# A change to a kernel

A Trainium2 kernel in raw Bass for eight cores. Each change is traced through the code before it is run; then its result is given, and at the end why.

## The inputs

From the reference program:

~~~python
kernel_name = 'mk_seq_preln_d1_jaxref_2048_92a719'
~~~

The reference program's inputs, by name, type and shape, before any split over the cores:

~~~text
L0_attn_x: float32 [8, 2048, 2048]
L0_attn_Wq: float32 [2048, 2048]
L0_attn_Wk: float32 [2048, 512]
L0_attn_Wv: float32 [2048, 512]
L0_attn_Wproj: float32 [2048, 2048]
L0_attn_q_gain: float32 [16]
L0_attn_q_A: float32 [2048, 16]
L0_attn_q_B: float32 [16, 2048]
L0_attn_k_A: float32 [2048, 16]
L0_attn_k_B: float32 [16, 512]
L0_attn_v_A: float32 [2048, 16]
L0_attn_v_B: float32 [16, 512]
L0_attn_p_A: float32 [2048, 16]
L0_attn_p_B: float32 [16, 2048]
L0_ffn_W_up: float32 [8192, 2048]
L0_ffn_W_gate: float32 [8192, 2048]
L0_ffn_W_down: float32 [2048, 8192]
~~~

## The kernel

This version passes the check below. Parts that the changes do not touch are left out, as marked.

~~~python
import numpy as np
from contextlib import ExitStack
import concourse.bass as bass
import concourse.mybir as mybir
from concourse.bass_utils import run_bass_kernel_spmd
F32 = mybir.dt.float32
BF16 = mybir.dt.bfloat16
I32 = mybir.dt.int32
AF = mybir.ActivationFunctionType
ALU = mybir.AluOpType
AX = mybir.AxisListType
B, T, D = 8, 2048, 2048
H, HKV, HD = 16, 4, 128
KV = HKV * HD
RANK = 16
DE = 8192
NT = T // 128
ND = D // 128
EPS_LN = 1e-5
EPS_RMS = float(np.finfo(np.float32).eps)
GAIN_MAX = 5.0
ENGS = ("sync", "gpsimd", "tensor", "vector", "scalar")
MAIN = {"tensor": "pe", "vector": "dv", "scalar": "ac", "gpsimd": "po"}
class Ctx:
    def __init__(self, handles):
        self.ops = {e: [] for e in ENGS}
        self.cnt = {}
        self.h = handles
        self.met = {}
    def new_sem(self, make, *names):
        for name in names:
            if name not in self.h:
                self.h[name] = make(name)
            self.cnt[name] = 0
    def wait(self, eng, *tokens):
        for tok in tokens:
            if tok is None:
                continue
            sem, tgt = tok
            assert 0 < tgt <= self.cnt[sem]
            if self.met.get((eng, sem), 0) >= tgt:
                continue
            self.met[eng, sem] = tgt
            h = self.h[sem]
            self.ops[eng].append(lambda e, h=h, tgt=tgt: e.wait_ge(h, tgt))
    def op(self, eng, fn, sem=None, inc=True):
        if not inc:
            self.ops[eng].append(fn)
            return None
        sem = sem or MAIN[eng]
        h = self.h[sem]
        self.cnt[sem] += 1
        self.ops[eng].append(lambda e, fn=fn, h=h: fn(e).then_inc(h, 1))
        return sem, self.cnt[sem]
    def dma(self, eng, sem, out, in_):
        h = self.h[sem]
        self.cnt[sem] += 16
        self.ops[eng].append(
            lambda e, o=out, i=in_, h=h: e.dma_start(
                out=o() if callable(o) else o, in_=i).then_inc(h, 16))
        return sem, self.cnt[sem]
    def now(self, sem):
        return (sem, self.cnt[sem]) if self.cnt[sem] else None
    def barrier(self):
        for eng in ENGS:
            self.wait(eng, *[self.now(s) for s in self.cnt if s not in ("gp", "gd")])
def make_consts():
    inv_freq = (1.0 / (np.float32(10000.0) **
                       (np.arange(0, 64, 2, dtype=np.float32) / np.float32(64.0))))
    freqs = np.arange(T, dtype=np.float32)[:, None] * inv_freq[None, :]
    def tiles(a):
        return np.ascontiguousarray(
            a.astype(np.float32).reshape(NT, 128, 32).transpose(1, 0, 2).reshape(128, 512))
# ... lines 74 to 79 left out
def build_program():
    nc = bass.Bass("TRN2", target_bir_lowering=False)
    C = make_consts()
    def inp(name, shape):
        return nc.dram_tensor(name, shape, F32, kind="ExternalInput").ap()
# ... lines 85 to 98 left out
    outT = nc.dram_tensor("outT", [D, T], F32, kind="ExternalOutput").ap()
    y_dram = nc.dram_tensor("y_scr", [4, 128, 16, 512], BF16, kind="Internal").ap()
    acc_d = nc.dram_tensor("acc_scr", [D, T], F32, kind="Internal").ap()
# ... lines 102 to 109 left out
    with ExitStack() as outer:
        def tensor(stack, make, name, shape, dt):
            if name not in made:
                made[name] = stack.enter_context(make(name, shape, dt))
            return made[name]
        def emit(general):
            ctx = Ctx(sems)
            ctx.new_sem(lambda n: outer.enter_context(nc.semaphore(n)),
# ... lines 118 to 126 left out
            def sbo(name, shape, dt):
                return tensor(outer, nc.sbuf_tensor, name, shape, dt)
# ... lines 129 to 152 left out
            def abs_load(slots, sems, frees):
                n = piece_next[0]
                if n >= len(pieces):
                    return
                piece_next[0] += 1
                mi, src, col = pieces[n]
                s = n % len(slots)
                wait("sync", frees[s])
                ld = dma("sync", sems[s], slots[s], src)
                pend.append((slots[s], col, ld, s))
            def abs_sum(eng, slots, sems, frees):
                buf, col, ld, s = pend.pop(0)
                wait(eng, ld)
                if eng == "scalar":
                    frees[s] = op("scalar", lambda e: e.activation(
                        buf, buf, AF.Abs, accum_out=pacc[:, col:col + 1]))
                else:
                    frees[s] = op("vector", lambda e: e.tensor_reduce(
                        pacc[:, col:col + 1], buf, AX.X, ALU.add, apply_absolute_value=True))
                abs_load(slots, sems, frees)
            frs = ExitStack()
            def sb(name, shape, dt):
                return tensor(frs, nc.sbuf_tensor, name, shape, dt)
            NCH = 12
# ... lines 177 to 197 left out
            NV = NT + 1
            vf_h = sb("vf", [128, NV * 128], F32)
            vf = vf_h[:].rearrange("p (t c) -> p t c", t=NV)
            wv = sb("wv", [128, NV], F32)
            NP_ = 8
            pr_h = sb("pring", [128, NP_ * 512], BF16)
            pr = [pr_h[:, i * 512:(i + 1) * 512] for i in range(NP_)]
            ss = sb("ss", [128, 8], F32)
            lss = sb("lss", [128, 8], F32)
            mq = sb("mq", [128, 8], F32)
            gv = sb("gv", [128, 20], F32)
            rden = sb("rden", [128, 4], F32)
            c1 = sb("c1", [128, 8], F32)
            t1s = [sb("t1a", [128, 4, 128], F32), sb("t1b", [128, 4, 128], F32)]
            ybs = [sb("yb0", [128, 4, 128], BF16), sb("yb1", [128, 4, 128], BF16),
                   sb("yb2", [128, 4, 128], BF16),
                   ya_h[:].rearrange("p (h c) -> p h c", h=4)]
            yst = [sb("yst0", [128, 4, 512], BF16), sb("yst1", [128, 4, 512], BF16)]
            pw_h = sb("pw", [128, 3 * 1024], F32)
            pw = [pw_h[:, i * 1024:(i + 1) * 1024] for i in range(3)]
            aq_h = sb("aq", [128, 1024], BF16)
            aq = aq_h[:, 0:768].rearrange("p (d r) -> p d r", d=ND)
            keep = sb("keep", [128, 128], BF16)
            neg = sb("neg", [128, 128], BF16)
            negt = sb("negt", [128, 128], BF16)
            dsh = aq_h[:].bitcast(F32).rearrange("p (h c) -> p h c", h=4)
            mx = sb("mx", [128, 20], F32)
            gn = sb("gn", [1, 16], F32)
            gflag = sb("gflag", [1, 2], I32)
# ... lines 227 to 231 left out
            G = tensor(frs, nc.psum_tensor, "gps", [128, 1536], F32)
            S = tensor(frs, nc.psum_tensor, "sps", [128, 1536], F32)
            Y = tensor(frs, nc.psum_tensor, "yps", [128, 1024], F32)
            TB = S[:, 1024:1536]
# ... lines 236 to 239 left out
            def rbank(i):
                return S[:, i * 512:(i + 1) * 512] if i < 3 else G[:, 1024:1536]
            def rbank_bf(i):
                return rbank(i).bitcast(BF16)
# ... lines 244 to 251 left out
            def load_w(g, c):
                i = (8 * g + c) % NCH
                wait("gpsimd", w_free[i])
                w_tok[g, c] = dma("gpsimd", "wc%d" % i, wch[i].rearrange("p d n -> p (d n)"),
                                  w_qkv[g, c])
# ... lines 257 to 260 left out
            def load_b(g):
                s = g % 2
                wait("gpsimd", zb, bm_free[s])
                dma("gpsimd", "bm%d" % s, bm[s][0:16, 0:512], b_q[:, g * 512:(g + 1) * 512])
                dma("gpsimd", "bm%d" % s, bm[s][16:32, 512:640], b_k[:, g * 128:(g + 1) * 128])
                bm_tok[g] = dma("gpsimd", "bm%d" % s, bm[s][32:48, 640:768],
                                b_v[:, g * 128:(g + 1) * 128])
# ... lines 268 to 293 left out
            TO = [0, 1, 2, 3, 15, 4, 14, 5, 13, 6, 12, 7, 11, 8, 10, 9]
# ... lines 295 to 317 left out
            def unit_banks(g, t):
                u = g * NT + TO.index(t)
                return (2 * u) % 3, (2 * u + 1) % 3
# ... lines 321 to 345 left out
            def unit_sq_q(g, t):
                bq, bk = unit_banks(g, t)
                wait("scalar", unit_tok[g, t, 0], sq_free)
                op("scalar", lambda e: e.activation(sq[:, 0:512], G[:, bq * 512:(bq + 1) * 512],
                                                    AF.Square))
            def unit_sq_k(g, t):
                bq, bk = unit_banks(g, t)
                vt = (g * NT + TO.index(t)) % NV
                assert vf_owner.get(vt) in y_posted
                vf_owner[vt] = g, t
                gk = G[:, bk * 512:bk * 512 + 256]
                wait("scalar", unit_tok[g, t, 1])
                unit_ready[g, t] = op("scalar", lambda e: e.activation(sq[:, 512:768], gk,
                                                                       AF.Square))
                wait("scalar", vf_free[vt])
                vf_tok[g, t] = op("scalar", lambda e: e.activation(
                    vf[:, vt, :], gk[:, 128:256], AF.Copy))
            def unit_ss(g, t):
                nonlocal sq_free, lss_free
                vt = (g * NT + TO.index(t)) % NV
                wait("vector", unit_ready[g, t], lss_free, mq_free)
                sq_free = op("vector", lambda e: e.reduce_sum(
                    ss[:, 0:6], sq[:].rearrange("p (h c) -> p h c", h=6), axis=AX.X))
                wait("vector", sq_free)
                m = op("vector", lambda e: e.tensor_scalar(ss[:, 6:7], ss[:, 5:6], 1e-24, None,
                                                           ALU.max))
                wait("vector", m, vf_free[vt])
                wv_tok[g, t] = op("vector", lambda e: e.reciprocal(wv[:, vt:vt + 1], ss[:, 6:7]))
                lss_free = wv_tok[g, t]
            def unit_ln(g, t):
                wait("scalar", sq_free, mq_free)
                a = op("scalar", lambda e: e.activation(lss[:, 0:5], ss[:, 0:5], AF.Ln,
                                                        bias=epsc[:, 1:2], scale=1.0))
                wait("scalar", a)
                unit_ready[g, t] = op("scalar", lambda e: e.activation(
                    lss[:, 0:5], lss[:, 0:5], AF.Exp, bias=0.0, scale=-0.5))
# ... lines 382 to 404 left out
            def unit_rot(g, t):
# ... lines 406 to 412 left out
                wait("gpsimd", cs2, qnd)
                wait("gpsimd", rab_free)
                op("gpsimd", lambda e: e.tensor_tensor(
                    ra.rearrange("p h (a c) -> p h a c", a=2), q4, cb, ALU.mult))
# ... lines 417 to 429 left out
            def unit_transpose(g, t, i, free):
                s = TO.index(t) % 2
                assert g == 0 or q_read[t] == g - 1
                out = rbank_bf(i)
                wait("tensor", cst, free, *unit_ready[g, t])
                for h in range(5):
                    tp = op("tensor", lambda e, h=h: e.transpose(
                        out[:, h * 128:(h + 1) * 128], qb[s][:, h, :], id_bf[:]))
                qb_free[s] = unit_end[0] = unit_ready[g, t] = tp
            def unit_evict(g, t, i):
                src = rbank_bf(i)
                wait("vector", unit_ready[g, t], qT_free[t], kv_free[g % 2])
                qT_tok[g, t] = op("vector", lambda e: e.tensor_copy(qT[:, t, :], src[:, 0:512]))
                kT_tok[g, t] = op("vector", lambda e: e.tensor_copy(
                    kT[g % 2][:, t * 128:(t + 1) * 128], src[:, 512:640]))
                return kT_tok[g, t]
# ... lines 446 to 449 left out
            def ln_load(j):
                s = j % 2
                wait("sync", x_free[s])
                rows = slice(TO[j] * 128, (TO[j] + 1) * 128)
                if s == 0:
                    ld = dma("sync", "xs0", xs[0], xb[rows, :])
                else:
                    dma("sync", "xs1", xs[1], xb[rows, 0:1024])
                    ld = dma("sync", "xs1", xs1b, xb[rows, 1024:2048])
                xl_tok[j] = ld
            def ln_halves(j):
                return ([xs[0][:, 0:1024], xs[0][:, 1024:2048]], [xs[1], xs1b])[j % 2]
            def ln_stats(j):
                halves = ln_halves(j)
                wait("vector", xl_tok[j], ln_mv[0])
                for k in range(4):
                    m = op("vector", lambda e, k=k: e.bn_stats(
                        st6[:, k, :], halves[k // 2][:, (k % 2) * 512:(k % 2 + 1) * 512]))
                wait("vector", m, ln_mv[1])
                return op("vector", lambda e: e.bn_aggr(mv[:, 0:2], st6[:]))
            def ln_rstd(m):
                wait("scalar", m)
                a = op("scalar", lambda e: e.activation(mv[:, 2:3], mv[:, 1:2], AF.Ln,
                                                        bias=epsc[:, 0:1], scale=1.0))
                wait("scalar", a)
                return op("scalar", lambda e: e.activation(mv[:, 3:4], mv[:, 2:3], AF.Exp,
                                                           bias=0.0, scale=-0.5))
            def ln_shift(a):
                wait("vector", a)
                ln_mv[0] = op("vector", lambda e: e.scalar_tensor_tensor(
                    mv[:, 4:5], mv[:, 0:1], -1.0, mv[:, 3:4], ALU.mult, ALU.mult))
            def ln_norm(j):
                s = j % 2
                halves = ln_halves(j)
                wait("scalar", ln_mv[0], xnb_free[s], xl_tok[j])
                for k in range(2):
                    a = op("scalar", lambda e, k=k: e.activation(
                        xnb[s][:, k * 1024:(k + 1) * 1024], halves[k], AF.Identity,
                        bias=mv[:, 4:5], scale=mv[:, 3:4]))
                ln_mv[1] = x_free[s] = a
                return a
# ... lines 491 to 508 left out
            def ln_lowrank(j, toks):
                nonlocal t_free
                js = slice(TO[j] * 128, (TO[j] + 1) * 128)
                wait("tensor", *toks)
                wait("tensor", t_free)
                for dt in range(ND):
                    tp = op("tensor", lambda e, dt=dt: e.matmul(
                        TB[0:48, 0:128], aq[:, dt, :], slabA[:, dt, js],
                        start=(dt == 0), stop=(dt == ND - 1)), inc=(dt == ND - 1))
                wait("vector", tp)
                t_free = xat_tok[TO[j]] = op("vector", lambda e: e.tensor_copy(
                    xat[:, js], TB[0:48, 0:128]))
# ... lines 521 to 567 left out
            NPAIR = len(pairs)
            PER = NPAIR // HKV
            LAG = 4
            ABS_A = 216
            W_LATE = 5
            def yts0():
                return made["xreg"][:, 0:4096].bitcast(BF16)
            def attention(general):
# ... lines 576 to 597 left out
                def turn():
                    ring.append(ring.pop(0))
                    return ring[-1]
                def due(queue, n):
                    for i, (slot, fn) in enumerate(queue):
                        if slot <= n:
                            queue.pop(i)
                            fn(n)
                            return True
                    return False
                def shift(n):
                    g, qt, _, _, _ = pairs[n]
                    bank = rbank(bank_of[n])
                    nch = qt // 4 + 1
                    wait("tensor", r_free[bank_of[n]], qT_tok[g, qt],
                         *[kT_tok[g, k] for k in range(qt + 1)])
                    last = ctx.now("gd")
# ... lines 615 to 640 left out
                def scores(n):
# ... lines 642 to 645 left out
                    bank = rbank(i)
                    wait("tensor", r_free[i], qT_tok[g, qt], kT_tok[g, kt], kT_tok[g, qt])
                    if general:
                        op("tensor", lambda e: e.matmul(
# ... lines 650 to 662 left out
                def soft(n):
                    g, qt, kt, first, last = pairs[n]
                    p = pr[n % NP_]
                    wait("scalar", s_tok[n], p_free[n % NP_])
                    a = op("scalar", lambda e: e.activation(
                        p, rbank(bank_of[n]), AF.Exp))
# ... lines 669 to 675 left out
                def weigh(n, slot):
# ... lines 677 to 681 left out
                    if first:
                        wait("tensor", y_free[y])
                    p = pr[n % NP_]
                    for h in range(4):
# ... lines 686 to 695 left out
                def y_place():
                    return len(y_of) % 2 if len(ring) == 4 else 0
                def y_start(g, qt, tp, slot):
# ... lines 699 to 702 left out
                    t1 = t1s[u % 2]
                    wait("vector", tp, *y_free)
                    m = op("vector", lambda e: e.reciprocal(
                        rden[:].rearrange("p (b h) -> p b h", b=2), Yv[y][:, :, :, 128]))
# ... lines 707 to 714 left out
                def late(slot, k):
                    return 2 * k if slot >= PER * (HKV - 1) else k
                def tm_read(slot):
                    for tile in open_tiles:
                        if tile[5] is y_reduce:
                            tile[1](slot)
                def y_product(tile, slot):
                    nonlocal tm_free
                    tm_read(slot)
                    g, qt, m = tile[2:5]
                    u = g * NT + TO.index(qt)
                    vb = vf[:, u % NV, :].unsqueeze(1).to_broadcast([128, 4, 128])
                    wait("gpsimd", m, vf_tok[g, qt], tm_free, rab_free)
                    tile[4] = op("gpsimd", lambda e: e.tensor_tensor(tm, t1s[u % 2][:], vb,
                                                                     ALU.mult))
                    tile[0] = slot + late(slot, 1)
                    tile[1] = lambda n: y_reduce(tile, n)
                    tile[5] = y_reduce
                def y_reduce(tile, slot):
# ... lines 734 to 737 left out
                    wait("vector", m, c_free[u % 2])
                    tm_free = rab_free = m = op("vector", lambda e: e.reduce_sum(c, tm,
                                                                                 axis=AX.X))
                    wait("vector", m, wv_tok[g, qt])
# ... lines 742 to 746 left out
                def y_finish(tile, slot):
                    nonlocal rab_free
                    g, qt, m = tile[2:5]
                    u = g * NT + TO.index(qt)
                    pos = u % 4
                    tm_read(slot)
                    if pos in yb_held:
                        yb_held[pos](slot)
                    y_posted.add((g, qt))
                    c = c1[:, u % 2 * 4:u % 2 * 4 + 4].unsqueeze(2).to_broadcast([128, 4, 128])
                    vb = vf[:, u % NV, :].unsqueeze(1).to_broadcast([128, 4, 128])
                    wait("gpsimd", m, rab_free)
                    m = op("gpsimd", lambda e: e.tensor_tensor(tm, vb, c, ALU.mult))
                    c_free[u % 2] = vf_free[u % NV] = m
                    wait("gpsimd", m, rd.get(pos))
                    m = op("gpsimd", lambda e: e.tensor_tensor(ybs[pos][:] if pos < 3 else ybs[pos],
                                                               t1s[u % 2][:], tm, ALU.add))
                    rab_free = t1_free[u % 2] = m
                    assert open_tiles.pop(0) is tile
                    def transpose(n):
                        if yb_held.get(pos) is transpose:
                            y_transpose(g, qt, m)
                    yb_held[pos] = transpose
                    for_bank.append((slot + late(slot, 3), transpose))
                def y_transpose(g, qt, yb_tok):
                    pos = (g * NT + TO.index(qt)) % 4
                    yb_held.pop(pos)
                    yb = ybs[pos]
                    i = turn()
                    out = rbank_bf(i)
                    wait("tensor", r_free[i], yb_tok)
                    for h in range(4):
                        tp = op("tensor", lambda e, h=h: e.transpose(
                            out[:, h * 128:(h + 1) * 128], yb[:, h, :], id_bf[:]))
                    rd[pos] = tp
                    next_slot.append(lambda: y_evict(g, qt, i, tp))
                def y_evict(g, qt, i, tp):
                    b, r = divmod(qt, 4)
                    k = (0, 0, 1, 1)[b]
                    wait("scalar", tp, ys_free[k], ys_first[0])
                    r_free[i] = op("scalar", lambda e: e.activation(
                        yst[k][:, :, r * 128:(r + 1) * 128],
                        rbank_bf(i)[:, 0:512].rearrange("p (h c) -> p h c", h=4), AF.Copy))
                    done = ys_done[b] = ys_done.get(b, 0) + 1
                    if done % 4 == 0:
                        wait("sync", r_free[i])
                        ys_free[k] = ys_tok[b] = dma(
                            "sync", "ys%d" % k, y_dram[b][:, 4 * g:4 * g + 4, :], yst[k][:])
                def place_unit(g, t):
                    i = turn()
                    unit_transpose(g, t, i, r_free[i])
                    def evict():
                        r_free[i] = unit_evict(g, t, i)
                    next_slot.append(evict)
                def unit_steps(g, t, part):
                    def do_qk(n):
                        unit_qk(g, t)
                        if (g, t) == (HKV - 1, TO[-1]):
                            ring.insert(0, 3)
                            r_free[3] = g_free[2]
                            y_free[1] = mq_read[0]
                        for_pool.append((n + 1, do_rot))
                    def do_rot(n):
                        tm_read(n)
                        unit_rot(g, t)
                        for_bank.append((n + 5, lambda m: place_unit(g, t)))
                    def do_ln(n):
                        unit_ln(g, t)
                        for_dve.insert(0, (n + 1, do_qk))
                    def do_ss(n):
                        unit_ss(g, t)
                        for_act.insert(0, (n + 1, do_ln))
                    def do_sq_k(n):
                        unit_sq_k(g, t)
                        for_dve.insert(0, (n + 1, do_ss))
                    if part == 0:
                        for_act.append((0, lambda n: unit_sq_q(g, t)))
                    else:
                        for_act.append((0, do_sq_k))
                def units():
                    for g in range(1, HKV):
                        for t in TO:
                            part = 0
                            for w in unit_mms(g, t):
                                if w:
                                    yield w
                                else:
                                    unit_steps(g, t, part)
                                    part += 1
                def tile_step(n, step):
                    for tile in open_tiles:
                        if tile[0] <= n and tile[5] is step:
                            tile[1](n)
                            return True
                    return False
                stream = units()
                done_mm, n_abs, n_av, bank_slot = 0, 0, 0, 0
                pw_args = (pw, ("pw0", "pw1", "pw2"), pw_free)
                for _ in range(3):
                    abs_load(*pw_args)
                UNIT_W = NT * 51
                n = -1
                while n < NPAIR or n_av < NPAIR or for_dve or for_bank or open_tiles or next_slot:
                    n += 1
                    g, r = divmod(n, PER)
                    if r == 0 and g < HKV - 1:
                        for c in range(8):
                            if (g + 1, c) not in w_tok:
                                load_w(g + 1, c)
                        load_b(g + 1)
                    if r == W_LATE and g + 2 < HKV:
                        for c in range(NCH - 8):
                            load_w(g + 2, c)
                    while next_slot:
                        next_slot.pop(0)()
                    if n < NPAIR:
                        scores(n)
                    if n >= bank_slot and due(for_bank, n):
                        bank_slot = n + 2
                    if g < HKV - 1:
                        want = UNIT_W * g + max(0, min(
                            UNIT_W, (r - W_LATE + 1) * UNIT_W // (PER - W_LATE)))
                        while done_mm < want:
                            done_mm += next(stream)
                    if g == HKV - 1:
                        for _ in stream:
                            pass
                    if n < NPAIR:
                        soft(n)
                    due(for_pool, n) or tile_step(n, y_finish) or tile_step(n, y_product)
# ... lines 877 to 883 left out
                    lag = 0
                    if n < NPAIR:
                        lag = (n * ABS_A // (3 * PER) if g < HKV - 1 else
                               ABS_A + (r + 1) * (256 - ABS_A) // PER) - n_abs
                    if not due(for_act, n) and lag > 0 and (g < HKV - 1 or lag > 2):
                        abs_sum("scalar", *pw_args)
                        n_abs += 1
                        lag -= 1
                    step = due(for_dve, n) or tile_step(n, y_reduce)
                    if lag > 0 and (not step or lag > 3):
                        abs_sum("vector", *pw_args)
                        n_abs += 1
# ... lines 896 to 898 left out
                    if n == PER * (HKV - 1) + 2:
                        wait("gpsimd", gemm_end[HKV - 1])
                        for i in range(16):
                            dma("gpsimd", "wp%d" % (i // 4), slabA_h[:, i * 2048:(i + 1) * 2048],
                                w_p[i])
                    if n == PER * (HKV - 1) + 90:
                        wait("sync", unit_end[0], ys_tok[0], kv_free[0])
                        yl_tok[0] = dma("sync", "yl0", yts0,
                                        y_dram[0].rearrange("p i t -> p (i t)"))
                while pend:
                    abs_sum("vector", *pw_args)
                assert not for_act and not for_pool and piece_next[0] == 256
                return [rab_free, p_free[(NPAIR - 1) % NP_], *ys_free, *pw_free,
                        *y_free, *r_free]
            start_at = {e: len(ctx.ops[e]) for e in ENGS}
            front_end = attention(general)
            end_at = {e: len(ctx.ops[e]) for e in ENGS}
            counts = {k: v for k, v in ctx.cnt.items() if k not in ("gp", "gd")}
            frs.close()
            def sk(name, shape, dt):
                return tensor(outer, nc.sbuf_tensor, name, shape, dt)
            slabB_h = sk("slabB", [128, ND * T], BF16)
            slabB = slabB_h[:].rearrange("p (s dt t) -> p s dt t", s=4, dt=ND)
            X = sk("xreg", [128, 18432], F32)
            ps = tensor(outer, nc.psum_tensor, "accps", [128, 4096], F32)
            def bank(i):
                return ps[:, i * 512:(i + 1) * 512]
            def xf(kb, n):
                return X[:, kb * 256:kb * 256 + n]
            def xh(kb, n):
                return X[:, kb * 256:kb * 256 + n // 2].bitcast(BF16)
            NB = 4
            PB = [0, 3, 1, 2]
# ... lines 932 to 937 left out
            accS, accQ = xf(68, 512), xf(70, 512)
            TBANK = [1, 2, 4, 5, 6]
            def xm(s, i):
                return places[(4 * s + i // 4) % 5][:, (i % 4) * 512:(i % 4 + 1) * 512]
            add_tok, apply_tok, sum_tok, sq_tok = {}, {}, {}, {}
            blk_end = [None] * NB
            stat_tok, rstd_tok, m2_free = [None] * NB, [None] * NB, [None] * NB
            xl_tok, xo_tok, mm_tok = {}, {}, {}
            tmp_free = [None, None]
            ya_bank_free = [None]
            ya_tok = [None]
            def load_y(s):
                wait("sync", *front_end)
                if s >= 2:
                    wait("sync", blk_end[s - 2])
                yl_tok[s] = dma("sync", "yl%d" % (s % 2), yts[s % 2]
                                .rearrange("p i t -> p (i t)"),
                                y_dram[PB[s]].rearrange("p i t -> p (i t)"))
            def load_x(s, g):
                n = 4 * s + g
                if n >= 5:
                    o, h = divmod(n - 5, 4)
                    wait("sync", apply_tok[o, 4 * h + 3], xo_tok[o, h], sq_tok[o, 4 * h + 3],
                         sum_tok[o, 4 * h + 3])
                wait("sync", *front_end)
                xl_tok[s, g] = dma(
                    "sync", "xl%d" % (n % 5), places[n % 5].rearrange("p (i t) -> p i t", i=4),
                    xT[g * 512:(g + 1) * 512, PB[s] * 512:(PB[s] + 1) * 512]
                    .rearrange("(i p) t -> p i t", p=128))
            def lowrank_y(s):
                wait("tensor", pab, yl_tok[s], ya_bank_free[0])
                for k in range(ND):
                    tp = op("tensor", lambda e, k=k: e.matmul(
                        bank(0)[0:48, :], pa[:, k, :], yts[s % 2][:, k, :],
                        start=(k == 0), stop=(k == ND - 1)), inc=(k == ND - 1))
                wait("scalar", tp, blk_end[s - 1] if s else None)
                ya_tok[0] = ya_bank_free[0] = op("scalar", lambda e: e.activation(
                    ya, bank(0)[0:48, :], AF.Copy))
            def proj_mm(s, i):
                n = s * ND + i
                bk = bank(TBANK[n % 5])
                if n >= 5:
                    wait("tensor", add_tok[divmod(n - 5, ND)])
                wait("tensor", ("wp%d" % (i // 4), 64), yl_tok[s])
                for k in range(ND):
                    op("tensor", lambda e, k=k: e.matmul(
                        bk, wpj[:, i, k, :], yts[s % 2][:, k, :],
                        start=(k == 0), stop=False), inc=False)
                wait("tensor", ya_tok[0])
                r = 32 * (i // 8)
                mm_tok[s, i] = op("tensor", lambda e: e.matmul(
                    bk, pb[r:r + 16, (i % 8) * 128:(i % 8 + 1) * 128], ya[r:r + 16, :],
                    start=False, stop=True))
                if i == ND - 1:
                    blk_end[s] = mm_tok[s, i]
            def proj_post(s, i):
                bk = bank(TBANK[(s * ND + i) % 5])
                g = i // 4
                x = xm(s, i)
                wait("vector", xl_tok[s, g], mm_tok[s, i])
                m = add_tok[s, i] = op("vector", lambda e: e.tensor_tensor(x, bk, x, ALU.add))
                wait("scalar", m)
                wait("gpsimd", m)
                if i == 0:
                    if s >= 1:
                        wait("scalar", stat_tok[s - 1])
                    a = op("scalar", lambda e: e.activation(accQ, x, AF.Square))
                else:
                    wait("scalar", sum_tok[s, i - 2] if i >= 3 else
                         (sum_tok[s - 1, ND - 1] if s else None))
                    a = op("scalar", lambda e: e.activation(sqs[i % 2], x, AF.Square))
                sq_tok[s, i] = a
                p = None
                if i == 1:
                    if s >= 1:
                        wait("gpsimd", stat_tok[s - 1], m2_free[s - 1])
                    p = op("gpsimd", lambda e: e.tensor_tensor(accS, xm(s, 0), x, ALU.add))
                elif i >= 2:
                    wait("gpsimd", sum_tok[s, i - 1])
                    p = op("gpsimd", lambda e: e.tensor_tensor(accS, accS, x, ALU.add))
                if i >= 1:
                    wait("gpsimd", a)
                    p = op("gpsimd", lambda e: e.tensor_tensor(accQ, accQ, sqs[i % 2], ALU.add))
                sum_tok[s, i] = p
                if i % 4 == 3:
                    wait("sync", m)
                    c = PB[s] * 512
                    xo_tok[s, g] = dma(
                        "sync", "xo%d" % ((4 * s + g) % 5),
                        acc_d[g * 512:(g + 1) * 512, c:c + 512]
                        .rearrange("(i p) t -> p i t", p=128),
                        places[(4 * s + g) % 5].rearrange("p (i t) -> p i t", i=4))
            def temps(s):
                if s < NB - 1:
                    return [late[:, 0:512], late[:, 512:1024]], late[:, 1024:1536]
                return sqs, accS
            def stats(s):
                m2 = temps(s)[1]
                wait("tensor", sum_tok[s, ND - 1], sq_tok[s, ND - 1], jm_set)
                wait("tensor", apply_tok[s - 1, ND - 1] if s else None, *front_end)
                s1 = op("tensor", lambda e: e.matmul(
                    bank(3), jm_f[:], accS, start=True, stop=True))
                stat_tok[s] = op("tensor", lambda e: e.matmul(
                    bank(7), jm_f[:], accQ, start=True, stop=True))
                wait("scalar", s1, *front_end)
                a = op("scalar", lambda e: e.activation(m2, bank(3), AF.Square))
                wait("vector", a, stat_tok[s])
                m = op("vector", lambda e: e.tensor_tensor(m2, bank(7), m2, ALU.subtract))
                wait("scalar", m)
                a = op("scalar", lambda e: e.activation(m2, m2, AF.Ln, bias=epsc[:, 0:1],
                                                        scale=1.0))
                wait("scalar", a)
                rstd_tok[s] = m2_free[s] = op("scalar", lambda e: e.activation(
                    bank(7), m2, AF.Exp, bias=0.0, scale=-0.5))
            def apply(s, i):
                tp = temps(s)[0][i % 2]
                wait("vector", rstd_tok[s], sum_tok[s, ND - 1], tmp_free[i % 2],
                     blk_end[s] if s == NB - 1 else None)
                m = op("vector", lambda e: e.tensor_tensor(tp, xm(s, i), bank(3), ALU.subtract))
                wait("vector", m)
                tmp_free[i % 2] = apply_tok[s, i] = op("vector", lambda e: e.tensor_tensor(
                    slabB[:, s, i, :], tp, bank(7), ALU.mult))
# ... lines 1060 to 1077 left out
            SA, SB, SC = xf(0, 2048), xf(16, 2048), xf(32, 2048)
# ... lines 1079 to 1081 left out
            NC, CE = 4, 16
# ... lines 1083 to 1089 left out
            NPAN = len(panels)
            MI = {"down": 0, "up": 1, "gate": 2}
# ... lines 1092 to 1100 left out
            def panel_src(k):
                kind, c, j = panels[k]
                if kind == "up":
                    return w_up[c * CE + j]
                if kind == "gate":
                    return w_gate[c * CE + j]
                return w_down[c * ND + j]
            def place(k):
                return 0 if k < 3 else (k - 2) % 3
            def load_panel(k):
                s = place(k)
                if k == 0:
                    wait("sync", blk_end[2])
                elif k < 3:
                    wait("sync", quant_tok[k - 1])
                elif k == 3:
                    wait("sync", blk_end[3])
                elif k == 4:
                    wait("sync", apply_tok[3, 15], xo_tok[3, 3])
                else:
                    wait("sync", quant_tok[k - 3])
                load_tok[k] = dma("sync", "ld%d" % s, (SA, SB, SC)[s], panel_src(k))
            def quant(k):
                src, t = (SA, SB, SC)[place(k)], tern[k % 3]
                mi = MI[panels[k][0]]
                wait("vector", load_tok[k])
                if k < 2:
                    wait("vector", blk_end[2])
                elif k == 2:
                    wait("vector", blk_end[3])
                else:
                    wait("vector", pan_tok[k - 3][3])
                m = op("vector", lambda e: e.tensor_scalar(
                    t, src, scl[:, 8 + mi:9 + mi], None, ALU.is_lt))
                wait("vector", m)
                quant_tok[k] = op("vector", lambda e: e.scalar_tensor_tensor(
                    t, src, scl[:, 4 + mi:5 + mi], t, ALU.is_gt, ALU.subtract))
            def load_acc(c, d):
                n = c * ND + d
                s = n % 3
                wait("gpsimd", *acc_free[s])
                if c >= 1:
                    wait("gpsimd", as_tok[n - ND])
                al_tok[n] = dma("gpsimd", "al%d" % s, accs[s], acc_d[d * 128:(d + 1) * 128, :])
            def mm_panel(k, tcs=(0, 1, 2, 3), before=()):
                kind, c, j = panels[k]
                s = k % 3
                st_ = (k % 2) * 4
                wait("tensor", quant_tok[k])
                for tc in tcs:
                    if k >= 2:
                        wait("tensor", evict[k - 2][tc])
                    elif st_ + tc in TBANK:
                        n = TBANK.index(st_ + tc)
                        wait("tensor", add_tok[3, 11 + (n - 59) % 5])
                    if tc == 3:
                        wait("tensor", *before)
                    for dt in range(16):
                        if kind == "down" and j == 0 and dt == 15:
                            wait("tensor", hid_last[tc])
                        mov = hid[:, dt, tc * 512:(tc + 1) * 512] if kind == "down" else \
                            slabB[:, tc, dt, :]
                        pan_tok[k][tc] = op("tensor", lambda e, tc=tc, dt=dt, mov=mov: e.matmul(
                            bank(st_ + tc), tern[s][:, dt * 128:(dt + 1) * 128], mov,
                            start=(dt == 0), stop=(dt == 15)), inc=(dt == 15))
            def evict_panel(k, tcs=(0, 1, 2, 3)):
                kind, c, j = panels[k]
                st_ = (k % 2) * 4
                for tc in tcs:
                    cs = slice(tc * 512, (tc + 1) * 512)
                    ds = slice(PB[tc] * 512, (PB[tc] + 1) * 512)
                    if kind == "up":
                        wait("scalar", pan_tok[k][tc], silu_used[tc])
                        evict[k][tc] = op("scalar", lambda e, tc=tc, cs=cs: e.activation(
                            silu[:, cs], bank(st_ + tc), AF.Silu, scale=scl[:, 1:2]))
                    elif kind == "gate":
                        wait("vector", pan_tok[k][tc], evict[k - 1][tc])
                        evict[k][tc] = op("vector", lambda e, tc=tc, cs=cs: e.tensor_tensor(
                            hid[:, j, cs], silu[:, cs], bank(st_ + tc), ALU.mult))
                        silu_used[tc] = hid_last[tc] = evict[k][tc]
                    else:
                        n = c * ND + j
                        a = n % 3
                        if tc == 0:
                            wait("vector", al_tok[n])
                        wait("vector", pan_tok[k][tc])
                        evict[k][tc] = op("vector", lambda e, tc=tc, ds=ds:
                                          e.scalar_tensor_tensor(
                                              accs[a][:, ds], bank(st_ + tc), scl[:, 12:13],
                                              accs[a][:, ds], ALU.mult, ALU.add))
                if kind == "down":
                    n = c * ND + j
                    a = n % 3
                    dst = outT if c == NC - 1 else acc_d
                    wait("gpsimd", evict[k][3])
                    as_tok[n] = dma("gpsimd", "as%d" % a, dst[j * 128:(j + 1) * 128, :], accs[a])
                    acc_free[a] = [as_tok[n]]
                    if n + 2 < NC * ND:
                        load_acc(*divmod(n + 2, ND))
            down_next = [0]
            down_pend = []
            def down_load():
                i = down_next[0]
                down_next[0] += 1
                s = i % 3
                wait("sync", *acc_free[s])
                down_pend.append((i, s, dma("sync", "pw%d" % s, accs[s], w_down[i])))
            def down_sum():
                i, s, ld = down_pend.pop(0)
                wait("scalar", ld)
                a = op("scalar", lambda e: e.activation(accs[s], accs[s], AF.Abs,
                                                        accum_out=pacc[:, i:i + 1]))
                acc_free[s] = [a]
            for g in range(4):
                load_x(0, g)
            load_y(1)
            load_x(1, 0)
            early = []
            for s in range(NB):
                if 1 <= s < NB - 1:
                    load_y(s + 1)
                lowrank_y(s)
                if s == 0:
                    for i in range(3):
                        proj_mm(s, i)
                        proj_post(s, i)
                else:
                    for i in range(3):
                        proj_mm(s, i)
                    stats(s - 1)
                    for i in range(ND):
                        apply(s - 1, i)
                        if i == 3:
                            load_x(s, 1)
                            proj_post(s, 0)
                        elif i == 7:
                            load_x(s, 2)
                            proj_post(s, 1)
                            proj_post(s, 2)
                            proj_mm(s, 3)
                            proj_mm(s, 4)
                        elif i == 11:
                            load_x(s, 3)
                            proj_post(s, 3)
                            proj_mm(s, 5)
                    if s + 1 < NB:
                        load_x(s + 1, 0)
                    proj_post(s, 4)
                    proj_post(s, 5)
                for i in range(3 if s == 0 else 6, ND):
                    proj_mm(s, i)
                    proj_post(s, i)
                    if s == 0 and i == 8:
                        up_s = finish_scale(1, 64, 128, bank(0))
                        gate_s = finish_scale(2, 192, 128, bank(0))
                        ya_bank_free.append(gate_s)
                    if s == NB - 1 and i in (6, 9, 12):
                        if early:
                            quant(len(early) - 1)
                        load_panel(len(early))
                        early.append(i)
            load_panel(3)
            mm_panel(0, (0, 1))
            stats(NB - 1)
            mm_panel(0, (2,))
            mm_panel(1, (0, 1, 2))
            for i in range(8):
                apply(NB - 1, i)
            quant(2)
            for i in range(8, ND):
                apply(NB - 1, i)
            ln2_done = apply_tok[NB - 1, ND - 1]
            xo_last = [xo_tok[NB - 1, g] for g in range(4)]
            acc_free[:] = [[ln2_done, *xo_last] for _ in range(3)]
            evict_panel(0, (0, 1, 2))
            wait("tensor", ln2_done)
            mm_panel(0, (3,))
            mm_panel(1, (3,))
            evict_panel(0, (3,))
            evict_panel(1)
            DOWN_AT = 28
            for k in range(NPAN):
                if 4 <= k + 3 < NPAN:
                    load_panel(k + 3)
                if 3 <= k + 2 < NPAN:
                    quant(k + 2)
                before = ()
                if k == DOWN_AT:
                    wait("tensor", evict[k - 2][3])
                    m = finish_scale(0, 0, 64, bank((k % 2) * 4 + 3))
                    before = (op("vector", lambda e: e.tensor_tensor(
                        scl[:, 12:13], scl[:, 2:3], scl[:, 0:1], ALU.mult)),)
                    load_acc(0, 0)
                    load_acc(0, 1)
                if k >= 2:
                    mm_panel(k, before=before)
                    evict_panel(k)
                while down_next[0] < min(64, (k + 1) * 64 // (DOWN_AT - 2)):
                    down_load()
                    if len(down_pend) > 2:
                        down_sum()
                if k == DOWN_AT - 2:
                    while down_pend:
                        down_sum()
            ctx.barrier()
            return ctx.ops, start_at, end_at, counts, gflag[0:1, 0:1], gfl
        fast, f0, f1, f_cnt, flag, flag_set = emit(False)
        full, g0, g1, g_cnt, _, _ = emit(True)
        assert f_cnt == g_cnt and f0 == g0
        for e in ENGS:
            assert len(fast[e]) - f1[e] == len(full[e]) - g1[e]
        def run(eng):
            def body(e):
# ... lines 1314 to 1337 left out
def _group_major(wq, wk, wv):
    w = np.concatenate([wq.reshape(D, 4, 512), wk.reshape(D, 4, 128),
                        wv.reshape(D, 4, 128)], axis=2)
    return np.ascontiguousarray(
        w.reshape(8, 2, 128, 4, 768).transpose(3, 0, 2, 1, 4).reshape(4, 8, 128, 1536))
def _panels_in(w):
    return np.ascontiguousarray(
        w.reshape(64, 128, 16, 128).transpose(0, 3, 2, 1).reshape(64, 128, 2048))
def _panels_down(w):
    return np.ascontiguousarray(
        w.reshape(16, 128, 4, 16, 128).transpose(2, 0, 4, 3, 1).reshape(64, 128, 2048))
# ... lines 1349 to 1374 left out
~~~

## The check

Each version is built for the chip and then run in the instruction-level simulator with its race detector on. The run must end, and the outputs must be finite and agree with the reference within bounds. A version can fail by a data race, a semaphore race, a deadlock, NaN or inf, wrong values, a read of memory that it has not written, or a refusal by the build. The simulator fills memory that was never written with NaN and refuses most reads of bytes that still belong to an earlier tile.

## Change 1, to the kernel above

~~~diff
--- before.py
+++ after.py
@@ -846,7 +846,7 @@
                     abs_load(*pw_args)
                 UNIT_W = NT * 51
                 n = -1
-                while n < NPAIR or n_av < NPAIR or for_dve or for_bank or open_tiles or next_slot:
+                while n < NPAIR or n_av < NPAIR:
                     n += 1
                     g, r = divmod(n, PER)
                     if r == 0 and g < HKV - 1:
@@ -908,10 +908,26 @@
                 while pend:
                     abs_sum("vector", *pw_args)
                 assert not for_act and not for_pool and piece_next[0] == 256
-                return [rab_free, p_free[(NPAIR - 1) % NP_], *ys_free, *pw_free,
-                        *y_free, *r_free]
+                while next_slot:
+                    next_slot.pop(0)()
+                while open_tiles:
+                    open_tiles[0][1](n)
+                ring[:] = [0]
+                early = [rab_free, p_free[(NPAIR - 1) % NP_], *pw_free]
+                banks = [y_free[1], y_free[1], r_free[3], None, r_free[1], r_free[2],
+                         y_free[0], y_free[0]]
+                def last_transpose():
+                    pos = next(iter(yb_held))
+                    yb_held[pos](n)
+                    next_slot.pop(0)()
+                    return len(yb_held)
+                def front_done():
+                    assert not yb_held
+                    return [*early, *ys_free, *r_free, *rd.values()]
+                return early, banks, last_transpose, front_done
             start_at = {e: len(ctx.ops[e]) for e in ENGS}
-            front_end = attention(general)
+            front_early, front_bank, last_transpose, front_done = attention(general)
+            front_end = [None]
             end_at = {e: len(ctx.ops[e]) for e in ENGS}
             counts = {k: v for k, v in ctx.cnt.items() if k not in ("gp", "gd")}
             frs.close()
@@ -947,7 +963,7 @@
             ya_bank_free = [None]
             ya_tok = [None]
             def load_y(s):
-                wait("sync", *front_end)
+                wait("sync", *front_early)
                 if s >= 2:
                     wait("sync", blk_end[s - 2])
                 yl_tok[s] = dma("sync", "yl%d" % (s % 2), yts[s % 2]
@@ -959,13 +975,13 @@
                     o, h = divmod(n - 5, 4)
                     wait("sync", apply_tok[o, 4 * h + 3], xo_tok[o, h], sq_tok[o, 4 * h + 3],
                          sum_tok[o, 4 * h + 3])
-                wait("sync", *front_end)
+                wait("sync", *(front_end if n else front_early))
                 xl_tok[s, g] = dma(
                     "sync", "xl%d" % (n % 5), places[n % 5].rearrange("p (i t) -> p i t", i=4),
                     xT[g * 512:(g + 1) * 512, PB[s] * 512:(PB[s] + 1) * 512]
                     .rearrange("(i p) t -> p i t", p=128))
             def lowrank_y(s):
-                wait("tensor", pab, yl_tok[s], ya_bank_free[0])
+                wait("tensor", pab, yl_tok[s], ya_bank_free[0], front_bank[0])
                 for k in range(ND):
                     tp = op("tensor", lambda e, k=k: e.matmul(
                         bank(0)[0:48, :], pa[:, k, :], yts[s % 2][:, k, :],
@@ -978,6 +994,8 @@
                 bk = bank(TBANK[n % 5])
                 if n >= 5:
                     wait("tensor", add_tok[divmod(n - 5, ND)])
+                else:
+                    wait("tensor", front_bank[TBANK[n]])
                 wait("tensor", ("wp%d" % (i // 4), 64), yl_tok[s])
                 for k in range(ND):
                     op("tensor", lambda e, k=k: e.matmul(
@@ -1211,18 +1229,26 @@
                 a = op("scalar", lambda e: e.activation(accs[s], accs[s], AF.Abs,
                                                         accum_out=pacc[:, i:i + 1]))
                 acc_free[s] = [a]
-            for g in range(4):
-                load_x(0, g)
+            load_x(0, 0)
             load_y(1)
-            load_x(1, 0)
             early = []
             for s in range(NB):
                 if 1 <= s < NB - 1:
                     load_y(s + 1)
                 lowrank_y(s)
                 if s == 0:
-                    for i in range(3):
+                    left = 1
+                    for i in range(5):
                         proj_mm(s, i)
+                        if i >= 1 and left:
+                            left = last_transpose()
+                    while left:
+                        left = last_transpose()
+                    front_end[:] = front_done()
+                    for g in range(1, 4):
+                        load_x(0, g)
+                    load_x(1, 0)
+                    for i in range(5):
                         proj_post(s, i)
                 else:
                     for i in range(3):
@@ -1247,7 +1273,7 @@
                         load_x(s + 1, 0)
                     proj_post(s, 4)
                     proj_post(s, 5)
-                for i in range(3 if s == 0 else 6, ND):
+                for i in range(5 if s == 0 else 6, ND):
                     proj_mm(s, i)
                     proj_post(s, i)
                     if s == 0 and i == 8:
@@ -1264,20 +1290,21 @@
             stats(NB - 1)
             mm_panel(0, (2,))
             mm_panel(1, (0, 1, 2))
-            for i in range(8):
+            evict_panel(0, (0, 1, 2))
+            for i in range(4):
                 apply(NB - 1, i)
             quant(2)
-            for i in range(8, ND):
+            mm_panel(2, (0, 1, 2))
+            for i in range(4, ND):
                 apply(NB - 1, i)
+            evict_panel(1, (0, 1, 2))
             ln2_done = apply_tok[NB - 1, ND - 1]
             xo_last = [xo_tok[NB - 1, g] for g in range(4)]
             acc_free[:] = [[ln2_done, *xo_last] for _ in range(3)]
-            evict_panel(0, (0, 1, 2))
             wait("tensor", ln2_done)
             mm_panel(0, (3,))
             mm_panel(1, (3,))
             evict_panel(0, (3,))
-            evict_panel(1)
             DOWN_AT = 28
             for k in range(NPAN):
                 if 4 <= k + 3 < NPAN:
@@ -1292,8 +1319,10 @@
                         scl[:, 12:13], scl[:, 2:3], scl[:, 0:1], ALU.mult)),)
                     load_acc(0, 0)
                     load_acc(0, 1)
+                if k == 1:
+                    evict_panel(1, (3,))
                 if k >= 2:
-                    mm_panel(k, before=before)
+                    mm_panel(k, (3,) if k == 2 else (0, 1, 2, 3), before=before)
                     evict_panel(k)
                 while down_next[0] < min(64, (k + 1) * 64 // (DOWN_AT - 2)):
                     down_load()
~~~

### Trace

**1. The hunks.**
- Attention loop: ends at `n >= NPAIR and n_av >= NPAIR`, no longer running until `for_dve`, `for_bank`, `open_tiles` and `next_slot` are empty.
- Attention tail: drains `next_slot` and `open_tiles`, sets `ring[:] = [0]`, returns `early`, `banks`, `last_transpose`, `front_done`. Touches `ybs`, `yst`, `r_free`, `y_free`, `rd`.
- Call site: `front_end = [None]` at first.
- `load_y`: waits `front_early`. `load_x`: waits `front_early` for n = 0, else `front_end`.
- `lowrank_y`, `proj_mm`: tensor waits on `front_bank[...]`, banks 0, 1, 2, 4, 5, 6.
- Start of phase 2: five `proj_mm(0, i)` with late transposes between them, then `front_done()`, then the remaining loads and posts. The `range` start becomes 5.
- End of phase 2: `evict_panel(0, (0,1,2))` earlier, `mm_panel(2, (0,1,2))` earlier, `evict_panel(1)` split, `evict_panel(1, (3,))` moved to k == 1, and `mm_panel(2, (3,))` in the loop.

**2. The bank list.** G is 1536 fp32 columns (3 banks), S 3 banks, Y 2 banks: with `accps` over the same eight, G is 0-2, S 3-5 and Y 6-7. `rbank(0..2)` is S, so banks 3, 4, 5; `rbank(3)` is `G[:, 1024:1536]`, bank 2. The list gives bank 2 `r_free[3]`, bank 4 `r_free[1]`, bank 5 `r_free[2]`, banks 6 and 7 `y_free[0]`, banks 0 and 1 `y_free[1]`. Bank 3 has None and belongs to `ring = [0]`. `TBANK = [1, 2, 4, 5, 6]` avoids bank 3. The two matrices of users agree, and late transposes do not share a bank with `proj_mm`.

**3. Does bank 7 lose its wait?** `front_done` returns no `y_free`. The first user is `stats(0)` on tensor, and tensor already waited `y_free[0]` at `proj_mm(0, 4)`, since `TBANK[4]` is 6. Bank 3 in `stats` waits `*front_end`, which by then holds `*r_free`. Closed by `wait("tensor", front_bank[TBANK[n]])`.

**4. Is the tail drain complete?** Each call of `open_tiles[0][1](n)` moves a tile on: product, reduce, finish, and `y_finish` pops it. `y_finish` calls `yb_held[pos](slot)` only if a tile four earlier is still held. With late tiles of 9 to 12 pairs and a transpose due 6 slots after finish, such a holder is long gone. `for_dve` is not drained; whether `y_start` is queued there lies in the left-out parts of `weigh`, so no fault is claimed. The last tile's `y_finish` sets `yb_held[pos]`, so `last_transpose` has at least one entry.

**5. Does `load_y(1)` read unfinished DRAM?** It reads `y_dram[PB[1]]` = block 3, and `front_early` has no `ys_free`. Block 3 holds qt 12 to 15, at TO indices 10, 8, 6, 4. Its last store goes out on ys1 after index 10. The evict of index 12 (qt 11, block 2, same `yst[1]`) does `wait("scalar", tp, ys_free[k], ...)`. If pairs follow TO, about 30 pairs (9 + 11 + 10) follow that tile, so the last `soft` on the scalar queue comes after that wait. The last `weigh` uses its result, and its token is `p_free[(NPAIR - 1) % NP_]`, which sync waits for. The Trainium skill page on DMA says only the full completion count shows that data landed; that count is what scalar waited for. Closed through this chain. Block 1 (`load_y(2)`) and block 2 (`load_y(3)`) come after `load_x(0, 1)` on sync, which waits the filled `front_end` with `*ys_free`.

**6. Do the queues close a cycle?** Sync: `load_x(0,0)`, `load_y(1)`, then the last ys1 store, which waits a scalar evict, which waits a transpose after `proj_mm(0, 1)`. That matmul waits `yl_tok[0]`, issued during attention, and wp0 tokens from gpsimd. None needs a later sync item. No cycle.

**7. Which buffers do the late transposes read?** The last tile is g = 3, qt = TO[15] = 9, so u = 3·16 + 15 = 63 and pos = 63 % 4 = 3. `ybs` has as entry 3 `ya_h[:].rearrange("p (h c) -> p h c", h=4)`. `y_finish` writes it on gpsimd: `ybs[pos]`, `t1s[u % 2][:], tm, ALU.add`. The reader is `y_transpose`, `yb[:, h, :]` on tensor, now only called from `last_transpose`, after `proj_mm(0, 1)` at the earliest. Question: does anything touch `ya_h` in between?

**8. The writer of `ya`.** `lowrank_y(0)` is issued before any late transpose: `op("scalar", ... e.activation(ya, bank(0)[0:48, :], AF.Copy))`. `ya` is read as `ya[r:r+16, :]` with 512 columns; `ya_h` is split into 4 x 128 = 512 columns of the same kind of operand. The definition of `ya` is in a left-out part, but handle and view follow the file's naming (`pw_h`/`pw`, `aq_h`/`aq`, `slabB_h`/`slabB`), so `ya` is taken as rows 0-47 of `ya_h`. The diff does not move it.

**9. What orders the two writes?** Scalar waits `tp` (the sixteen low-rank matmuls) and, for s = 0, nothing more. Tensor before `tp` waits `pab`, `yl_tok[0]` (issued at slot `PER * 3 + 90`), and `front_bank[0]` = `y_free[1]`, a release of the Y accumulator. None of these is the gpsimd add of tile 63: that add follows `y_start`, product and reduce, and its token `m` is waited by tensor only inside `y_transpose`. `rab_free` carries it to sync by `front_early`, but tensor does not wait for a sync load made after that before `tp`. So gpsimd's write of `ybs[3]` and scalar's write of `ya` have no order. The engines run independently and meet only at semaphores, as the Trainium skill's architecture page says.

**10. Which damage follows on each schedule?** If gpsimd is first, scalar overwrites rows 0-47 of the held yb tile, and the transpose sends wrong y for those tokens. `proj_mm(0, 0)` does `wait("tensor", ya_tok[0])` before `last_transpose`, so on this schedule the transpose always reads the damaged rows. If gpsimd is second, the low-rank operand `ya` is damaged under `proj_mm(0, i)`. Before the change, tensor issued transpose 63 (waiting `m`) ahead of the low-rank matmuls, and scalar's wait on `tp` covered it.

**11. Remaining front memory.** `load_x(0, 0)` fills `places[0]` and `load_y(1)` fills `yts[1]` while `ybs[0..2]` and `yst[1]` can be live; the addresses are in left-out lines, so nothing is concluded.

**12. Tail panels.** `mm_panel(2, (0,1,2))` uses banks 0-2, waits `quant_tok[2]` and `evict[0][tc]`, now issued before. `mm_panel(2, (3,))` waits `evict[0][3]`. `evict_panel(1, (3,))` waits `pan_tok[1][3]` and `evict[0][3]`, and `evict_panel(2)`'s use of `silu` waits `silu_used[tc]`. `quant(3)` on vector before it waits `pan_tok[0][3]`, issued earlier. The order closes.

**13. Weighing.** The banks, the DRAM reads and the tail close. The reuse of `ya_h` does not: two engines write the same bytes unordered on every schedule, which the race detector should meet before any comparison; wrong values would be the next symptom. The doubt is the unseen definition of `ya`. Forecast: a data race on SBUF.

Verdict before the run: it fails with a data race (chance of passing: 14 in 100).

### Result

The version failed with a data race.

~~~text
RaceCondition: Single-core race (core 0)
WRITE(ya) without proper synchronization with prior op WRITE(ya) which is Activation instruction #1168, but this WRITE is only synchronized with Activation instructions through #1167.
Prior Instruction I-43716 : ACT Activation out=[dt.bfloat16@ya_set:[[512, 48], [1, 512]]] in=[dt.float32@accps_set:[[4096, 48], [1, 512]], 0, 1, 0] func=ActivationFunctionType.Copy  update:S[ac]++1
Current Instruction I-2590 :  PL TensorTensor out=[dt.bfloat16@ya_set:[[512, 128], [1, 512]]] in=[dt.float32@t1b_set:[[512, 128], [1, 512]], dt.float32@rab_set:[[640, 128], [1, 512]]] op=AluOpType.add  update:S[po]++1
~~~

## Trying a fix

Step 9 found it: prior I-43716, Activation #1168, is `lowrank_y(0)`'s copy into `ya`; current I-2590 is Pool's add into `ybs[3]`, the same `ya_set`. The copy must follow tile 63's transpose, so the early `proj_mm` calls must postpone their low-rank matmuls.

~~~diff
--- before.py
+++ after.py
@@ -987,5 +987,9 @@
                         bank(0)[0:48, :], pa[:, k, :], yts[s % 2][:, k, :],
                         start=(k == 0), stop=(k == ND - 1)), inc=(k == ND - 1))
-                wait("scalar", tp, blk_end[s - 1] if s else None)
+                if s:
+                    copy_ya(tp, blk_end[s - 1])
+                return tp
+            def copy_ya(tp, free):
+                wait("scalar", tp, free)
                 ya_tok[0] = ya_bank_free[0] = op("scalar", lambda e: e.activation(
                     ya, bank(0)[0:48, :], AF.Copy))
@@ -1002,4 +1006,8 @@
                         bk, wpj[:, i, k, :], yts[s % 2][:, k, :],
                         start=(k == 0), stop=False), inc=False)
+                if n >= 5:
+                    proj_low(s, i)
+            def proj_low(s, i):
+                bk = bank(TBANK[(s * ND + i) % 5])
                 wait("tensor", ya_tok[0])
                 r = 32 * (i // 8)
@@ -1236,5 +1244,5 @@
                 if 1 <= s < NB - 1:
                     load_y(s + 1)
-                lowrank_y(s)
+                low_tok = lowrank_y(s)
                 if s == 0:
                     left = 1
@@ -1249,5 +1257,7 @@
                         load_x(0, g)
                     load_x(1, 0)
+                    copy_ya(low_tok, None)
                     for i in range(5):
+                        proj_low(s, i)
                         proj_post(s, i)
                 else:
~~~

Scalar now copies `ya` after `y_evict` of tile 63 has waited for its transpose, which waited for Pool's add. The five sums stay open in banks 1, 2, 4, 5 and 6, and the transposes use bank 3, so none clears another. No wait closes a cycle and no memory is added. The doubt is step 11: `load_x(0, 0)` or `load_y(1)` may cover a live `ybs` or `yst` buffer. Chance of passing: 77 in 100.

The patched version passed the check.

The patched version passed, so no second fault showed; it was not run on a chip. The patch cures the fault. Given up: the copy and the five matmuls of `proj_low` that read `ya` for i = 0 to 4 now follow all late transposes; the sixteen matmuls of `lowrank_y(0)` and the five sets of sixteen in `proj_mm` stay where change 1 put them. "The copy must follow tile 63's transpose" is too strong: separate storage for `ybs[3]` or `ya` would also remove the conflict. The forecast's doubt about step 11 rests on left-out addresses.

## Why change 1 failed

The rule comes from the code and the message: when two engines use the same bytes and at least one of them writes, a semaphore chain has to lead from the earlier use to the later one.

In the original kernel tensor waited for the add and issued tile 63's transpose ahead of the low-rank matmuls, so `tp` covered both the add and the transpose's read.

A chip would be harmed too: the Trainium skill's architecture page says engines synchronize only through semaphores. Either order damages rows 0-47 of tile 63 or the `ya` operand (not run).

The trace in hindsight. The trace's forecast was right, and by the real cause. Steps 7 to 9 decided it and hold.

Step 8 guessed that `ya` is rows 0-47 of `ya_h`; the message supports it with 48 rows against 128 rows of one set. Step 5 assumed that pairs follow `TO`, step 4 left `for_dve` open, and step 11 left addresses open. The failing run settles none of these; the patched version's clean check speaks for them in the simulator only. Step 12 rests on panel kinds in left-out lines.

To carry over. When the last uses of rotating buffers are moved past the start of the next phase, work out which slot the last tiles take and check whether that slot's storage is written by the next phase. Then look for a semaphore chain from the late writer and its last reader to that new writer.
